# A change to a kernel

A Trainium2 kernel in Tile. Each change is traced through the code before it is run; then its result is given, and at the end why.

## The kernel

This version passes the check below. Parts that the changes do not touch are left out, as marked.

~~~python
from contextlib import ExitStack
import concourse.bass as bass
import concourse.tile as tile
from concourse import mybir
from concourse.masks import make_identity
from concourse._compat import with_exitstack
FP = mybir.dt.float32
AF = mybir.ActivationFunctionType
ALU = mybir.AluOpType
AX = mybir.AxisListType
PSUM = bass.MemoryType.PSUM
DRAM = bass.MemoryType.DRAM
P = 128
BK = 512
HEAD = 8
GRP = 4
SLOT = 32
KS = 16
I32 = mybir.dt.int32
FR = mybir.dt.float32r
MAX_LOGIT = 75
HI = -4096
def _cuts(n, w):
    return [(s, min(w, n - s)) for s in range(0, n, w)]
# ... lines 25 to 47 left out
):
    nc = tc.nc
    N, C = x.shape
    assert C == P
    HD = wq.shape[0]
    assert HD == C * HEAD
    KC = HD // P
    NG = C // GRP
    rows = _cuts(N, P)
    NT = len(rows)
    NF = N // P
    REM = N - NF * P
    cols = _cuts(N, BK)
    NC = len(cols)
    assert NC <= 6
    EPS = 1e-5
    const = ctx.enter_context(tc.tile_pool(name="const", bufs=1))
    keep = ctx.enter_context(tc.tile_pool(name="keep", bufs=1))
    dram = ctx.enter_context(tc.tile_pool(name="dram", bufs=1, space=DRAM))
    ident = const.tile([P, P], FP, name="ident")
    make_identity(nc, ident)
    ones = const.tile([P, P], FP, name="ones")
    nc.gpsimd.memset(ones, 1.0)
    eps = const.tile([P, 1], FP, name="eps")
    nc.gpsimd.memset(eps, EPS)
    x_sb = keep.tile([P, NT, C], FP, name="x_sb")
    deg = keep.tile([P, NT], FP, name="deg")
    nc.gpsimd.memset(deg, 1.0)
# ... lines 76 to 81 stand in the diff
    rowbase = keep.tile([P, NT], FP, name="rowbase")
    with tc.tile_pool(name="iotas", bufs=1) as ip:
        ri = ip.tile([P, N], I32, name="ri")
        nc.gpsimd.iota(ri, pattern=[[-1, N]], base=N, channel_multiplier=0)
        nc.vector.tensor_copy(revj, ri)
        bi = ip.tile([P, NT], I32, name="bi")
        nc.gpsimd.iota(bi, pattern=[[P, NT]], base=0, channel_multiplier=1)
        nc.vector.tensor_copy(rowbase, bi)
        nc.vector.tensor_scalar_mul(rowbase, rowbase, float(N))
    adj_flat = adj.rearrange("n m -> (n m)").rearrange("(e o) -> e o", o=1)
    def columns(pool, m, sz, t, idx, val):
        k = m.shape[1]
        f = pool.tile([P, k], FP, name="col_f")
        nc.vector.tensor_scalar(f[:sz], m[:sz], -1.0, float(N), ALU.mult, ALU.add)
        nc.vector.tensor_copy(idx[:sz], f[:sz])
        e = pool.tile([P, k], FP, name="ent_f")
        nc.vector.tensor_scalar(
            e[:sz], f[:sz], rowbase[:sz, t : t + 1], float(N * N - 1), ALU.add, ALU.min
        )
        at = pool.tile([P, k], I32, name="ent")
        nc.vector.tensor_copy(at[:sz], e[:sz])
        for i in range(k):
            nc.gpsimd.indirect_dma_start(
                out=val[:sz, i : i + 1],
                out_offset=None,
                in_=adj_flat,
                in_offset=bass.IndirectOffsetOnAxis(ap=at[:sz, i : i + 1], axis=0),
            )
        there = pool.tile([P, k], FP, name="there")
# ... lines 111 to 117 stand in the diff
        m = pool.tile([P, KS], FP, name="key_m")
        for i in range(0, KS, 8):
            if i:
                nc.vector.scalar_tensor_tensor(
                    key[:sz], key[:sz], m[:sz, i - 1 : i], key[:sz], ALU.is_lt, ALU.mult
                )
            nc.vector.max(m[:sz, i : i + 8], key[:sz])
        nc.vector.tensor_copy(last[:sz, t : t + 1], m[:sz, KS - 1 : KS])
        columns(pool, m, sz, t, nbr[:, t], nval[:, t])
    def load_rows(eng, dst, src):
        if NF:
            eng.dma_start(dst[:, :NF], src[: NF * P].rearrange("(t p) c -> p t c", p=P))
        if REM:
            eng.dma_start(dst[:REM, NF], src[NF * P :])
    def store_rows(eng, dst, src):
        if NF:
            eng.dma_start(dst[: NF * P].rearrange("(t p) c -> p t c", p=P), src[:, :NF])
        if REM:
            eng.dma_start(dst[NF * P :], src[:REM, NF])
    load_rows(nc.sync, x_sb, x)
    def row_of(pool, src, name):
        r = pool.tile([1, src.shape[0]], FP, name=name)
        nc.sync.dma_start(r, src.rearrange("(o c) -> o c", o=1))
        return r
    def column_of(pool, src, name):
        r = pool.tile([src.shape[0], 1], FP, name=name)
        nc.sync.dma_start(r, src.rearrange("(c o) -> c o", o=1))
        return r
    def transposed(pool, work, ps, src, name):
        r, c = src.shape
        nr, ncc = r // P, c // P
        nat = work.tile([P, nr, c], FP, name=f"{name}_nat", tag="w_nat")
        nc.sync.dma_start(nat, src.rearrange("(t p) c -> p t c", p=P))
        dst = pool.tile([P, ncc, r], FP, name=name)
# ... lines 152 to 160 left out
    def norm_relu(pool, ps, name):
# ... lines 162 to 165 left out
        for t, (_, sz) in enumerate(rows):
# ... lines 167 to 172 left out
        for t, (_, sz) in enumerate(rows):
# ... lines 174 to 178 left out
        for t0, tw in _cuts(NT, 4):
            pt = ps.tile([P, BK], FP, name="ln_ps", tag="tr")
            s0 = rows[t0][0]
# ... lines 182 to 189 left out
    with ExitStack() as ph:
        lp = ph.enter_context(tc.tile_pool(name="l0", bufs=1))
        ap = ph.enter_context(tc.tile_pool(name="l0_adj", bufs=3))
        tp = ph.enter_context(tc.tile_pool(name="l0_adjT", bufs=3))
        ps = ph.enter_context(tc.tile_pool(name="l0_ps", bufs=4, space=PSUM))
        pm = ph.enter_context(tc.tile_pool(name="l0_pm", bufs=2, space=PSUM))
# ... lines 196 to 198 left out
        for t, (r0, sz) in enumerate(rows):
# ... lines 200 to 202 left out
            at = tp.tile([P, NT, P], FP, name="a_tr")
            for m0, mw in _cuts(NT, 4):
                pt = ps.tile([P, 4, P], FP, name="a_ps", tag="tr")
                whole = sum(rows[m0 + m][1] == P for m in range(mw))
# ... lines 207 to 215 left out
                    nc.scalar.copy(at[:REM, NF, :sz], pt[:REM, whole, :sz])
            store_rows(nc.gpsimd, adjT[:, r0 : r0 + sz], at[:, :, :sz])
        h, hT = norm_relu(lp, ps, "0")
        dinv = lp.tile([P, NT], FP, name="dinv")
        nc.scalar.activation(dinv, deg, AF.Sqrt)
        nc.vector.tensor_scalar_add(dinv, dinv, 1e-8)
        nc.vector.reciprocal(dinv, dinv)
        fc = lp.tile([P, NT, C], FP, name="fc")
        for t, (r0, sz) in enumerate(rows):
            pf = pm.tile([P, C], FP, name="fc_ps", tag="mm")
            nc.tensor.matmul(pf[:sz], hT[:, r0 : r0 + sz], w0_sb, start=True, stop=False)
            nc.tensor.matmul(pf[:sz], ones[0:1, :sz], b0_sb, start=False, stop=True)
            nc.vector.tensor_scalar_mul(fc[:sz, t], pf[:sz], dinv[:sz, t : t + 1])
        for t, (r0, sz) in enumerate(rows):
            at = tp.tile([P, NT, P], FP, name="a_tr")
            load_rows(nc.sync, at[:, :, :sz], adjT[:, r0 : r0 + sz])
            po = pm.tile([P, C], FP, name="l0_o", tag="mm")
            for m, (_, mz) in enumerate(rows):
                nc.tensor.matmul(
                    po[:sz], at[:mz, m, :sz], fc[:mz, m], start=m == 0, stop=m == NT - 1
                )
            nc.vector.scalar_tensor_tensor(
                x_sb[:sz, t], po[:sz], dinv[:sz, t : t + 1], x_sb[:sz, t], ALU.mult, ALU.add
            )
    VW = HEAD + 1
    q_c = dram.tile([P, N + 1, HEAD], FP, name="q_c")
    k_c = dram.tile([P, N + 1, HEAD], FP, name="k_c")
    v_c = dram.tile([P, N + 1, VW], FP, name="v_c")
# ... lines 244 to 251 stand in the diff
            return [(0, n, sh, r)]
        return [(0, P - sh, sh, r), (P - sh, n, 0, r + 1)]
    def from_heads(eng, dst, src, d, t0, nt, n=P):
        for p0, p1, c, r in runs(d, t0, n):
            eng.dma_start(dst[p0:p1], src[c : c + p1 - p0, r : r + nt])
# ... lines 257 to 265 stand in the diff
        op = ph.enter_context(tc.tile_pool(name="l1o", bufs=2))
        ps = ph.enter_context(tc.tile_pool(name="l1p_ps", bufs=2, space=PSUM))
        pm = ph.enter_context(tc.tile_pool(name="l1p_pm", bufs=6, space=PSUM))
        def by_head(src, name, bound=None):
            nat = wk_pool.tile([P, KC, C], FP, name=f"{name}_nat", tag="w_nat")
            nc.sync.dma_start(nat, src.rearrange("(t p) c -> p t c", p=P))
            if bound is not None:
                sq = wk_pool.tile([P, KC, C], FP, name="sq")
                n2 = wk_pool.tile([P, KC], FP, name="n2")
                nc.vector.tensor_tensor(sq, nat, nat, ALU.mult)
                nc.vector.reduce_sum(n2, sq, axis=AX.X)
                nc.vector.tensor_reduce(bound, n2, axis=AX.X, op=ALU.max)
            dst = lp.tile([P, HEAD, C], FP, name=name)
            for i0, iw in _cuts(KC, 4):
                pt = ps.tile([P, BK], FP, name="w_ps", tag="tr")
                for i in range(iw):
                    nc.tensor.transpose(pt[:, i * P : (i + 1) * P], nat[:, i0 + i], ident)
                c0, cw = i0 * P // HEAD, iw * P // HEAD
                nc.vector.tensor_copy(
                    dst[:, :, c0 : c0 + cw],
                    pt[:, : iw * P].rearrange("p (c h) -> p h c", h=HEAD),
                )
            return dst
        wT = [
            by_head(w, f"wT{i}", top[:, i : i + 1] if i < 2 else None)
            for i, w in enumerate((wq, wk, wv))
        ]
        _, hT = norm_relu(lp, ps, "1")
        zero = lp.tile([P, VW], FP, name="zero")
        nc.gpsimd.memset(zero, 0.0)
        for dst in (q_c, k_c, v_c):
            nc.sync.dma_start(dst[:, N], zero[:, : dst.shape[2]])
        for c0, cw in cols:
            for i, (dst, wd) in enumerate(((q_c, HEAD), (k_c, HEAD), (v_c, VW))):
                ot = op.tile([P, BK, wd], FP, name=f"qkv{i}")
                if i == 2:
                    nc.gpsimd.memset(ot[:, :, HEAD:], 1.0)
                for e in range(HEAD):
                    pq = pm.tile([P, BK], FP, name="qkv_ps", tag="mm")
                    nc.tensor.matmul(
                        pq[:, :cw], wT[i][:, e], hT[:, c0 : c0 + cw], start=True, stop=True
                    )
                    scale = 0.5 * C**-0.5 if i == 0 else 1.0
                    if e % 2:
                        nc.scalar.mul(ot[:, :cw, e], pq[:, :cw], scale)
# ... lines 311 to 333 stand in the diff
                    f[e].bitcast(I32), raw.bitcast(I32), HI, None, ALU.bitwise_and
                )
# ... lines 336 to 527 stand in the diff
        g_l = ph.enter_context(tc.tile_pool(name="l1g_l", bufs=1, space=PSUM))
        g_t = ph.enter_context(tc.tile_pool(name="l1g_t", bufs=1, space=PSUM))
        g_o = ph.enter_context(tc.tile_pool(name="l1g_o", bufs=1, space=PSUM))
        q_f = dram.tile([N, P, HEAD], FP, name="q_f")
# ... lines 532 to 559 stand in the diff
            for r0, sz in rows:
                for src, dst in ((q_c, q_f), (k_c, k_f), (v_c, v_f)):
                    b = gw.tile([P, P, src.shape[2]], FP, name="bounce", tag="b")
                    nc.sync.dma_start(b[:, :sz], src[:, r0 : r0 + sz])
                    nc.sync.dma_start(dst[r0 : r0 + sz].rearrange("r c h -> c r h"), b[:, :sz])
        def flat(src):
            return src.rearrange("r c h -> (r c) h")
        with tc.For_i(0, heads) as d:
            nat = []
            for src in (q_f, k_f, v_f):
                a = gp.tile([P, NT, src.shape[2]], FP, name=f"g_nat{len(nat)}")
                f = flat(src)[bass.ds(d * N, N)]
                load_rows(nc.sync, a, f)
                nat.append(a)
            q, k, v = nat
            kT = gp.tile([HEAD, N], FP, name="g_kT")
            for t, (r0, sz) in enumerate(rows):
                pt = g_t.tile([P, BK], FP, name="g_tr", tag="tr")
                nc.tensor.transpose(pt[:HEAD, :sz], k[:sz, t], ident[:sz, :sz])
                nc.vector.tensor_copy(kT[:, r0 : r0 + sz], pt[:HEAD, :sz])
            o = gp.tile([P, NT, HEAD], FP, name="g_o")
            for t, (r0, sz) in enumerate(rows):
                an = gw.tile([P, N], FP, name="g_adj")
                nc.sync.dma_start(an[:sz], adj[r0 : r0 + sz])
                pt = g_t.tile([P, BK], FP, name="g_tr", tag="tr")
                nc.tensor.transpose(pt[:HEAD, :sz], q[:sz, t], ident[:sz, :sz])
                qT = gw.tile([HEAD, P], FP, name="g_qT")
                nc.vector.tensor_copy(qT[:, :sz], pt[:HEAD, :sz])
                pl = g_l.tile([P, NC, BK], FP, name="g_l")
                for c, (c0, cw) in enumerate(cols):
                    nc.tensor.matmul(
                        pl[:sz, c, :cw], qT[:, :sz], kT[:, c0 : c0 + cw], start=True, stop=True
                    )
                    nc.vector.tensor_tensor(
                        an[:sz, c0 : c0 + cw], an[:sz, c0 : c0 + cw], pl[:sz, c, :cw], ALU.add
                    )
                mx = gw.tile([P, 1], FP, name="g_mx")
                nc.vector.tensor_reduce(mx[:sz], an[:sz], axis=AX.X, op=ALU.max)
                nc.vector.tensor_scalar_mul(mx[:sz], mx[:sz], -2.0)
                nc.scalar.activation(an[:sz], an[:sz], AF.Exp, bias=mx[:sz], scale=2.0)
                po = g_o.tile([P, VW], FP, name="g_acc")
                for m, (m0, mz) in enumerate(rows):
                    pt = g_t.tile([P, BK], FP, name="g_tr", tag="tr")
                    nc.tensor.transpose(
                        pt[:mz, :sz], an[:sz, m0 : m0 + mz], ident[:sz, :sz]
                    )
                    pT = gw.tile([P, P], FP, name="g_pT")
                    nc.vector.tensor_copy(pT[:mz, :sz], pt[:mz, :sz])
                    nc.tensor.matmul(
                        po[:sz], pT[:mz, :sz], v[:mz, m], start=m == 0, stop=m == NT - 1
                    )
                rs = gw.tile([P, 1], FP, name="g_rs")
                nc.vector.reciprocal(rs[:sz], po[:sz, HEAD:])
                nc.vector.tensor_scalar_mul(o[:sz, t], po[:sz, :HEAD], rs[:sz])
            store_rows(nc.sync, flat(o_f)[bass.ds(d * N, N)], o)
        with tc.For_i(0, once):
            for r0, sz in rows:
# ... lines 617 to 645 stand in the diff
        ap = ph.enter_context(tc.tile_pool(name="l2_adj", bufs=4))
        ps = ph.enter_context(tc.tile_pool(name="l2_ps", bufs=2, space=PSUM))
        wnT = transposed(lp, wk_pool, ps, wn2, "wnT")
        wcT = transposed(lp, wk_pool, ps, wc2, "wcT")
        bias = column_of(lp, bn2, "bn2_sb")
        bc_sb = column_of(lp, bc2, "bc2_sb")
        g_sb = column_of(lp, gamma, "g_sb")
        be_sb = column_of(lp, beta, "be_sb")
        nc.vector.tensor_tensor(bias, bias, bc_sb, ALU.add)
        h, hT = norm_relu(lp, ps, "2")
        di = lp.tile([P, NT], FP, name="di")
        nc.vector.tensor_scalar(di, deg, 0.0, None, ALU.is_equal)
        nc.vector.tensor_tensor(di, di, deg, ALU.add)
        nc.vector.reciprocal(di, di)
        diB = lp.tile([P, N], FP, name="diB")
        for t, (r0, sz) in enumerate(rows):
            dg = lp.tile([P, P], FP, name="dg", tag="dg", bufs=2)
            nc.vector.tensor_scalar_mul(dg[:sz, :sz], ident[:sz, :sz], di[:sz, t : t + 1])
            pd = ps.tile([P, BK], FP, name="d_ps", tag="tr")
            nc.tensor.matmul(pd[:, :sz], ones[:sz], dg[:sz, :sz], start=True, stop=True)
            nc.scalar.copy(diB[:, r0 : r0 + sz], pd[:, :sz])
        ag = lp.tile([C, N], FP, name="ag")
        with tc.tile_pool(name="l2_pa", bufs=1, space=PSUM) as pa:
            pg = pa.tile([C, NC, BK], FP, name="pg")
            for t, (r0, sz) in enumerate(rows):
                a = ap.tile([P, N], FP, name="a2")
                nc.sync.dma_start(a[:sz], adj[r0 : r0 + sz])
# ... lines 673 to 708 left out
    with ExitStack() as ph:
        lp = ph.enter_context(tc.tile_pool(name="l3", bufs=1))
# ... lines 711 to 717 left out
        with tc.tile_pool(name="l3w", bufs=1) as wk_pool, tc.tile_pool(
            name="l3_pw", bufs=4, space=PSUM
        ) as ps, tc.tile_pool(name="l3_tab", bufs=4) as tp:
# ... lines 721 to 742 left out
        def gated(pool, t, sz, idx, val, k):
            g = pool.tile([P, k, 2 * C], FP, name="g")
            for i in range(k):
                nc.gpsimd.indirect_dma_start(
                    out=g[:sz, i],
                    out_offset=None,
                    in_=gate_d,
                    in_offset=bass.IndirectOffsetOnAxis(ap=idx[:sz, i : i + 1], axis=0),
# ... lines 751 to 763 left out
        with tc.tile_pool(name="l3_more", bufs=2) as mp, tc.tile_pool(
            name="l3_mps", bufs=1, space=PSUM
        ) as ps:
# ... lines 767 to 777 left out
            with tc.For_i(0, rounds):
                for t, (r0, sz) in enumerate(rows):
                    key = mp.tile([P, N], FP, name="key")
# ... lines 781 to 799 left out
        gp = ph.enter_context(tc.tile_pool(name="l3_g", bufs=4))
        sm = ph.enter_context(tc.tile_pool(name="l3_sm", bufs=2))
        ps = ph.enter_context(tc.tile_pool(name="l3_ps", bufs=3, space=PSUM))
        pm = ph.enter_context(tc.tile_pool(name="l3_pm", bufs=3, space=PSUM))
        for t, (r0, sz) in enumerate(rows):
            z = gated(gp, t, sz, nbr[:, t], nval[:, t], KS)
            pu = ps.tile([C, P], FP, name="sup_ps")
# ... lines 807 to 813 left out
            po = pm.tile([P, C], FP, name="l3_o")
# ... lines 815 to 847 left out
~~~

## The check

Each version is built for the chip and then run in the instruction-level simulator with its race detector on. The run must end, and the outputs must be finite and agree with the reference within bounds. A version can fail by a data race, a semaphore race, a deadlock, NaN or inf, wrong values, a read of memory that it has not written, or a refusal by the build. The simulator fills memory that was never written with NaN and refuses most reads of bytes that still belong to an earlier tile. Tile gives a tile its slot at its first write; tiles of one tag take their slots in the order in which the code first writes them, while other ready work may be reordered; a deadlock over slots is found when the kernel is built. The race detector takes semaphore waits and drains, with what follows from them, as order. Queue order serves between TensorE's matmuls and transposes, except in the row-tile case below; on another engine it does not order a compute instruction's write after an earlier compute instruction's read, whatever the distance. It also counts as data races, when nothing orders them, two engines on one PSUM bank and 32-partition quadrant, reads included; two matmuls from different row tiles of one tiling mode into one bank and quadrant; and two Pool instructions in which different Q7 cores both read or both write the same 16 partitions, the cores being counted from each operand's start partition. A wait on an engine's compute instruction covers its earlier compute instructions. Most reads of SBUF or PSUM bytes last written under another tensor's name are refused, padding included.

## Change 1, to the kernel above

~~~diff
--- before.py
+++ after.py
@@ -76,6 +76,7 @@
     adjT = dram.tile([N, N], FP, name="adjT")
     nbr = keep.tile([P, NT, KS], I32, name="nbr")
     nval = keep.tile([P, NT, KS], FP, name="nval")
+    nc.gpsimd.memset(nval, 0.0)
     last = keep.tile([P, NT], FP, name="last")
     nc.gpsimd.memset(last, 0.0)
     revj = keep.tile([P, N], FP, name="revj")
@@ -111,7 +112,7 @@
         nc.vector.tensor_scalar(there[:sz], m[:sz], 0.0, None, ALU.is_gt)
         nc.vector.tensor_tensor(val[:sz], val[:sz], there[:sz], ALU.mult)
     def neighbours(pool, big, t, sz, a):
-        key = big.tile([P, N], FP, name="key")
+        key = big.tile([P, N], FP, name="key", tag="big")
         nc.vector.scalar_tensor_tensor(
             key[:sz], a[:sz], 0.0, revj[:sz], ALU.not_equal, ALU.mult
         )
@@ -244,8 +245,10 @@
     o_c = dram.tile([P, N, HEAD], FP, name="o_c")
     KW = NF * P + P
     VT = GRP * NT * VW
-    kT_d = dram.tile([NG, P, KW], FP, name="kT_d")
-    v_d = dram.tile([NG, P, VT + GRP * SLOT], FP, name="v_d")
+    q_n = dram.tile([N, C, HEAD], FP, name="q_n")
+    kv_n = dram.tile([N + 1, C, 2 * HEAD], FP, name="kv_n")
+    more_n = dram.tile([N, C, VW], FP, name="more_n")
+    o_g = dram.tile([NG, P, GRP * NT * VW], FP, name="o_g")
     def runs(d, t0, n=P):
         sh, r = d * N % P, d * N // P + t0
         if sh + n <= P:
@@ -257,9 +260,9 @@
     def to_heads(eng, dst, src, d, t0, nt, n=P):
         for p0, p1, c, r in runs(d, t0, n):
             eng.dma_start(dst[c : c + p1 - p0, r : r + nt], src[p0:p1])
-    top = keep.tile([P, 3], FP, name="top")
-    amax = keep.tile([P, NT], FP, name="amax")
-    nc.gpsimd.memset(amax, 0.0)
+    top = keep.tile([P, 4], FP, name="top")
+    x1_d = dram.tile([P, NT * C], FP, name="x1_d")
+    nc.sync.dma_start(x1_d, x_sb.rearrange("p t c -> p (t c)"))
     with ExitStack() as ph:
         lp = ph.enter_context(tc.tile_pool(name="l1p", bufs=1))
         wk_pool = ph.enter_context(tc.tile_pool(name="l1w", bufs=2))
@@ -311,23 +314,48 @@
                     else:
                         nc.vector.tensor_scalar_mul(ot[:, :cw, e], pq[:, :cw], scale)
                 nc.sync.dma_start(dst[:, c0 : c0 + cw], ot[:, :cw])
+    def load_wo(lp, wk_pool, ps, tag):
+        wo_nat = wk_pool.tile([P, HD], FP, name="wo_nat", tag=tag)
+        nc.sync.dma_start(wo_nat, wo)
+        wo_h = wo_nat.rearrange("p (c k) -> p k c", k=HEAD)
+        woT = lp.tile([P, HEAD, C], FP, name="woT")
+        for k0, kw in _cuts(HEAD, 4):
+            pt = ps.tile([P, 4, C], FP, name="wo_ps", tag="tr")
+            for k in range(kw):
+                nc.tensor.transpose(pt[:, k], wo_h[:, k0 + k], ident)
+            nc.vector.tensor_copy(woT[:, k0 : k0 + kw], pt[:, :kw])
+        return woT
+    def project_out(op, ps, woT, t):
+        r0, sz = rows[t]
+        o = op.tile([P, P, HEAD], FP, name="o_cr", tag="tmp")
+        nc.sync.dma_start(o[:, :sz], o_c[:, r0 : r0 + sz])
+        yield
+        po = ps.tile([P, C], FP, name="l1_o", tag="tr")
+        for k in range(HEAD):
+            nc.tensor.matmul(
+                po[:sz], o[:, :sz, k], woT[:, k], start=k == 0, stop=k == HEAD - 1
+            )
+        nc.vector.tensor_tensor(x_sb[:sz, t], x_sb[:sz, t], po[:sz], ALU.add)
+        yield
+    NB = -(-N // BK)
+    BW = -(-N // NB // 2) * 2
+    blocks = _cuts(N, BW)
+    CH = 3
     with ExitStack() as ph:
-        nat = ph.enter_context(tc.tile_pool(name="l1_nat", bufs=1))
-        atp = ph.enter_context(tc.tile_pool(name="l1_atp", bufs=NF + 2))
-        arp = ph.enter_context(tc.tile_pool(name="l1_arp", bufs=2))
+        lp = ph.enter_context(tc.tile_pool(name="l1_c", bufs=1))
+        knp = ph.enter_context(tc.tile_pool(name="l1_kn", bufs=1))
         kp = ph.enter_context(tc.tile_pool(name="l1_k", bufs=2))
-        knp = ph.enter_context(tc.tile_pool(name="l1_kn", bufs=1))
-        vp = ph.enter_context(tc.tile_pool(name="l1_v", bufs=2))
-        qp = ph.enter_context(tc.tile_pool(name="l1_q", bufs=2))
-        lg = ph.enter_context(tc.tile_pool(name="l1_lg", bufs=5))
+        lg = ph.enter_context(tc.tile_pool(name="l1_lg", bufs=4))
+        big = ph.enter_context(tc.tile_pool(name="l1_big", bufs=3))
+        tm = ph.enter_context(tc.tile_pool(name="l1_tm", bufs=2))
         sm = ph.enter_context(tc.tile_pool(name="l1_sm", bufs=2))
-        ps_l = ph.enter_context(tc.tile_pool(name="l1_psl", bufs=3, space=PSUM))
+        ps_l = ph.enter_context(tc.tile_pool(name="l1_psl", bufs=2, space=PSUM))
         ps_o = ph.enter_context(tc.tile_pool(name="l1_pso", bufs=1, space=PSUM))
         ps_t = ph.enter_context(tc.tile_pool(name="l1_pst", bufs=1, space=PSUM))
-        LAG = 3
-        BY_POOL = (2, 5, 8, 12, 15, 18)
-        def split(raw, nt, name, his, los):
-            four = knp.tile([P, nt, GRP, 4, HEAD], FP, name=name)
+        LAG = 2
+        HT = 12
+        def split(raw, his, los):
+            four = knp.tile([P, HT, GRP, 4, HEAD], FP, name="four")[:, : raw.shape[2]]
             f = [four[:, :, :, e].rearrange("p t i k -> p i t k") for e in range(4)]
             for e in his:
                 nc.vector.tensor_scalar(
@@ -336,192 +364,279 @@
             for e in los:
                 nc.gpsimd.tensor_tensor(f[e], raw, f[his[0]], ALU.subtract)
             return four
-        def first_kv(g):
-            raw = knp.tile([P, GRP, NT, HEAD], FP, name="k_raw")
-            v = vp.tile([P, VT + GRP * SLOT], FP, name="v")
+        def prepare(g, got):
+            kraw = knp.tile([P, GRP, NT, HEAD], FP, name="k_raw")
+            qraw = knp.tile([P, GRP, NT, HEAD], FP, name="q_raw")
+            v = kp.tile([P, VT + GRP * SLOT], FP, name="v")
             rest = v[:, VT:].rearrange("p (i k) -> p i k", i=GRP)
             nc.gpsimd.memset(rest, 0.0)
             vm = v[:, :VT].rearrange("p (i t k) -> p i t k", i=GRP, k=VW)
             for i in range(GRP):
                 d = g * GRP + i
-                from_heads(nc.sync, raw[:, i], k_c, d, 0, NT)
+                from_heads(nc.sync, kraw[:, i], k_c, d, 0, NT)
+                from_heads(nc.sync, qraw[:, i], q_c, d, 0, NT)
                 from_heads(nc.sync, vm[:, i], v_c, d, 0, NT)
                 if REM:
                     o = rest[SLOT * i : SLOT * i + REM, i : i + 1, :VW]
                     from_heads(nc.sync, o, v_c, d, NF, 1, REM)
-            nc.sync.dma_start(v_d[g], v)
-            four = split(raw, NT, "k_four", (0, 1), (2, 3))
+            yield
             kT = kp.tile([P, KW], FR, name="kT")
+            qT = kp.tile([P, N], FR, name="qT")
+            got.append((kT, qT, v))
             nc.gpsimd.memset(kT[:, NF * P :].bitcast(FP), 0.0)
+            for raw, his, los, dst in ((kraw, (0, 1), (2, 3), kT), (qraw, (0, 2), (1, 3), qT)):
+                for m0, mw in _cuts(NT, 4):
+                    if m0 % HT == 0:
+                        four = split(raw[:, :, m0 : min(NT, m0 + HT)], his, los)
+                        yield
+                    pt = ps_t.tile([P, BK], FP, name="f_ps", tag="tr")
+                    for m in range(mw):
+                        mz = rows[m0 + m][1]
+                        nc.tensor.transpose(
+                            pt[:, m * P : m * P + mz],
+                            four[:mz, m0 % HT + m].rearrange("p i e k -> p (i e k)"),
+                            ident[:mz, :mz],
+                        )
+                    w = min(NF - m0, mw) * P
+                    if dst is qT:
+                        w = min(N - m0 * P, mw * P)
+                    nc.vector.tensor_copy(dst[:, m0 * P : m0 * P + w], pt[:, :w])
+                    if dst is kT and w < mw * P:
+                        for i in range(GRP):
+                            b = slice(SLOT * i, SLOT * (i + 1))
+                            o = NF * P + SLOT * i
+                            nc.vector.tensor_copy(kT[b, o : o + REM], pt[b, w : w + REM])
+                    yield
+        def sums(g, oT):
+            ro = lp.tile([P, NT, GRP, VW], FP, name="o_raw")
             for m0, mw in _cuts(NT, 4):
-                pt = ps_t.tile([P, BK], FP, name="k_ps", tag="tr")
+                pt = ps_t.tile([P, 4, GRP, SLOT], FP, name="o_ps", tag="tr")
                 for m in range(mw):
-                    mz = rows[m0 + m][1]
+                    r0, mz = rows[m0 + m]
                     nc.tensor.transpose(
-                        pt[:, m * P : m * P + mz],
-                        four[:mz, m0 + m].rearrange("p i e k -> p (i e k)"),
-                        ident[:mz, :mz],
+                        pt[:mz, m].rearrange("p i k -> p (i k)"), oT[:, r0 : r0 + mz], ident
                     )
                 w = min(NF - m0, mw)
-                nc.vector.tensor_copy(kT[:, m0 * P : (m0 + w) * P], pt[:, : w * P])
+                nc.vector.tensor_copy(ro[:, m0 : m0 + w], pt[:, :w, :, :VW])
                 if w < mw:
-                    for i in range(GRP):
-                        b = slice(SLOT * i, SLOT * (i + 1))
-                        o = NF * P + SLOT * i
-                        nc.vector.tensor_copy(kT[b, o : o + REM], pt[b, w * P : w * P + REM])
-            nc.sync.dma_start(kT_d[g], kT.bitcast(FP))
-            return kT, v
-        def next_kv(g):
-            kT = kp.tile([P, KW], FR, name="kT")
-            nc.sync.dma_start(kT.bitcast(FP), kT_d[g])
-            v = vp.tile([P, VT + GRP * SLOT], FP, name="v")
-            nc.sync.dma_start(v, v_d[g])
-            return kT, v
-        def load_group(g, b0_, sub):
-            kT, v = first_kv(g) if b0_ == 0 else next_kv(g)
-            nt = len(sub)
-            raw = qp.tile([P, GRP, nt, HEAD], FP, name="q_raw")
+                    nc.vector.tensor_copy(ro[:REM, NF], pt[:REM, w, :, :VW])
+                yield
+            flat = ro.rearrange("p t i k -> p (t i k)")
+            w = NF * GRP * VW
+            nc.sync.dma_start(o_g[g, :, :w], flat[:, :w])
+            if REM:
+                nc.sync.dma_start(o_g[g, :REM, w:], flat[:REM, w:])
+            yield
+        def by_node(g):
+            w = GRP * NT * HEAD
+            raws = big.tile([P, 2 * w + GRP * NT * VW], FP, name="n_raw", tag="big")
+            raw = [
+                raws[:, o : o + w].rearrange("p (i t k) -> p i t k", i=GRP, t=NT) for o in (0, w)
+            ]
+            vr = raws[:, 2 * w :].rearrange("p (i t k) -> p i t k", i=GRP, t=NT)
             for i in range(GRP):
-                from_heads(nc.sync, raw[:, i], q_c, g * GRP + i, b0_ // P, nt)
-            four = split(raw, nt, "q_four", (0, 2), (1, 3))
-            qT = qp.tile([P, BK], FR, name="qT")
-            pt = ps_t.tile([P, BK], FP, name="q_ps", tag="tr")
-            w = 0
-            for j, (_, sz) in enumerate(sub):
-                nc.tensor.transpose(
-                    pt[:, j * P : j * P + sz],
-                    four[:sz, j].rearrange("p i e k -> p (i e k)"),
-                    ident[:sz, :sz],
-                )
-                w += sz
-            nc.vector.tensor_copy(qT[:, :w], pt[:, :w])
-            return kT, v, qT
-        def attend(group, bw, at, at_rest):
-            kT, v, qT = group
-            acc = ps_o.tile([P, BK], FP, name="acc")
-            waiting = []
-            last_t = NF if REM else NF - 1
-            def times_values():
-                t, p = waiting.pop(0)
+                d = g * GRP + i
+                from_heads(nc.sync, raw[0][:, i], k_c, d, 0, NT)
+                from_heads(nc.sync, raw[1][:, i], q_c, d, 0, NT)
+                from_heads(nc.sync, vr[:, i], v_c, d, 0, NT)
+            yield
+            kv = lp.tile([P, NT, GRP, 2, HEAD], FP, name="n_kv")
+            qn = lp.tile([P, NT, GRP, HEAD], FP, name="n_q")
+            for dst, src in (
+                (kv[:, :, :, 0], raw[0]),
+                (kv[:, :, :, 1], vr[:, :, :, :HEAD]),
+                (qn, raw[1]),
+            ):
+                nc.gpsimd.tensor_copy(dst, src.rearrange("p i t k -> p t i k"))
+                yield
+            hs = slice(g * GRP, (g + 1) * GRP)
+            store_rows(
+                nc.sync,
+                kv_n[:N, hs].rearrange("n i k -> n (i k)"),
+                kv.rearrange("p t i e k -> p t (i e k)"),
+            )
+            store_rows(
+                nc.sync, q_n[:, hs].rearrange("n i k -> n (i k)"), qn.rearrange("p t i k -> p t (i k)")
+            )
+            yield
+        def search(t):
+            r0, sz = rows[t]
+            a = big.tile([P, N], FP, name="an", tag="big")
+            nc.sync.dma_start(a[:sz], adj[r0 : r0 + sz])
+            yield
+            neighbours(sm, big, t, sz, a)
+            yield
+        def from_neighbours(t):
+            r0, sz = rows[t]
+            q = tm.tile([P, C, HEAD], FP, name="c_q", tag="c_q", bufs=1)
+            nc.sync.dma_start(q[:sz], q_n[r0 : r0 + sz])
+            w = sm.tile([P, KS], FP, name="c_w")
+            nc.scalar.activation(w[:sz], nval[:sz, t], AF.Exp, scale=2.0)
+            nc.vector.tensor_scalar_add(w[:sz], w[:sz], -1.0)
+            acc = lp.tile([P, C, VW], FP, name="c_acc")
+            nc.gpsimd.memset(acc, 0.0)
+            S = 2
+            for s0 in range(0, KS, S):
+                kv = big.tile([P, S, C, 2, HEAD], FP, name="c_kv", tag="big")
+                for e in range(S):
+                    nc.gpsimd.indirect_dma_start(
+                        out=kv[:sz, e].rearrange("p c e k -> p (c e k)"),
+                        out_offset=None,
+                        in_=kv_n.rearrange("n c k -> n (c k)"),
+                        in_offset=bass.IndirectOffsetOnAxis(
+                            ap=nbr[:sz, t, s0 + e : s0 + e + 1], axis=0
+                        ),
+                    )
+                yield
+                c = sm.tile([P, S, C], FP, name="c_c")
+                for e in range(S):
+                    z = tm.tile([P, C, HEAD], FP, name="c_z", tag="tmp")
+                    nc.vector.tensor_tensor(z[:sz], kv[:sz, e, :, 0], q[:sz], ALU.mult)
+                    yield
+                    nc.vector.reduce_sum(c[:sz, e], z[:sz], axis=AX.X)
+                    yield
+                nc.scalar.activation(c[:sz], c[:sz], AF.Exp, scale=2.0)
+                yield
+                nc.vector.tensor_tensor(
+                    c[:sz], c[:sz], w[:sz, s0 : s0 + S, None].to_broadcast([sz, S, C]), ALU.mult
+                )
+                for e in range(S):
+                    z = tm.tile([P, C, HEAD], FP, name="c_z", tag="tmp")
+                    nc.vector.tensor_tensor(
+                        z[:sz],
+                        kv[:sz, e, :, 1],
+                        c[:sz, e, :, None].to_broadcast([sz, C, HEAD]),
+                        ALU.mult,
+                    )
+                    yield
+                    nc.vector.tensor_tensor(
+                        acc[:sz, :, :HEAD], acc[:sz, :, :HEAD], z[:sz], ALU.add
+                    )
+                    nc.vector.tensor_tensor(
+                        acc[:sz, :, HEAD], acc[:sz, :, HEAD], c[:sz, e], ALU.add
+                    )
+                    yield
+            nc.sync.dma_start(more_n[r0 : r0 + sz], acc[:sz])
+            yield
+        def normalise(g):
+            w = GRP * VW
+            ro = tm.tile([P, NT, GRP, VW], FP, name="r_raw", tag="tmp")
+            co = tm.tile([P, NT, GRP, VW], FP, name="r_more", tag="c_q", bufs=1)
+            flat = ro.rearrange("p t i k -> p (t i k)")
+            nc.sync.dma_start(flat[:, : NF * w], o_g[g, :, : NF * w])
+            if REM:
+                nc.sync.dma_start(flat[:REM, NF * w :], o_g[g, :REM, NF * w :])
+            hs = slice(g * GRP, (g + 1) * GRP)
+            load_rows(
+                nc.sync,
+                co.rearrange("p t i k -> p t (i k)"),
+                more_n[:, hs].rearrange("n i k -> n (i k)"),
+            )
+            yield
+            rs = sm.tile([P, NT, GRP], FP, name="r_rs")
+            on = lp.tile([P, GRP, NT, HEAD], FP, name="r_on")
+            for t0, nt, sz in ((0, NF, P), (NF, 1, REM)):
+                if not (nt and sz):
+                    continue
+                ts = slice(t0, t0 + nt)
+                nc.vector.tensor_tensor(ro[:sz, ts], ro[:sz, ts], co[:sz, ts], ALU.add)
+                nc.vector.reciprocal(rs[:sz, ts], ro[:sz, ts, :, HEAD])
+                nc.vector.tensor_tensor(
+                    on[:sz, :, ts].rearrange("p i t k -> p t i k"),
+                    ro[:sz, ts, :, :HEAD],
+                    rs[:sz, ts, :, None].to_broadcast([sz, nt, GRP, HEAD]),
+                    ALU.mult,
+                )
                 for i in range(GRP):
-                    o = (i * NT + t) * VW if t < NF else VT + SLOT * i
+                    to_heads(nc.sync, o_c, on[:sz, i, ts], g * GRP + i, t0, nt, sz)
+                yield
+        woT = load_wo(lp, big, ps_t, "big")
+        z = lp.tile([C, 2 * HEAD], FP, name="kv_z")
+        nc.gpsimd.memset(z, 0.0)
+        nc.sync.dma_start(kv_n[N], z)
+        beside = [(search(t), -1) for t in range(NT)]
+        beside += [(by_node(g), -1) for g in range(NG)]
+        beside += [(from_neighbours(t), -1) for t in range(NT)]
+        done = 0
+        for t, (r0, sz) in enumerate(rows):
+            need = min((((r0 + sz) * P - 1) // N) // GRP, NG - 1)
+            while done <= need:
+                beside.append((normalise(done), done))
+                done += 1
+            beside.append((project_out(tm, ps_t, woT, t), need))
+        def step(summed):
+            while beside and beside[0][1] < summed:
+                try:
+                    next(beside[0][0])
+                    return
+                except StopIteration:
+                    beside.pop(0)
+        def run(gen):
+            for _ in gen:
+                pass
+        items = [(t, i) for t in range(NF) for i in range(GRP)] + ([(NF, 0)] if REM else [])
+        chunks = [items[o : o + CH] for o, _ in _cuts(len(items), CH)]
+        last_t = items[-1][0]
+        def times_values(waiting, acc, v, bw):
+            chunk, p = waiting.pop(0)
+            for e, (t, i) in enumerate(chunk):
+                for j in [i] if t < NF else range(GRP):
+                    o = (j * NT + t) * VW if t < NF else VT + SLOT * j
                     nc.tensor.matmul(
-                        acc[SLOT * i : SLOT * (i + 1), :bw],
+                        acc[SLOT * j : SLOT * (j + 1), :bw],
                         v[:, o : o + SLOT],
-                        p[:, i if t < NF else 0, :bw],
+                        p[:, e, :bw],
                         start=t == 0,
                         stop=t == last_t,
                     )
-            for t in range(NF):
-                p = lg.tile([P, GRP, BK], FP, name="p")
-                for u in range(GRP // 2):
-                    s = ps_l.tile([P, 2, BK], FP, name="sT")
-                    for e in range(2):
-                        b = slice(SLOT * (2 * u + e), SLOT * (2 * u + e + 1))
+        got = []
+        run(prepare(0, got))
+        for g in range(NG):
+            kT, qT, v = got[-1]
+            oT_new = kp.tile([P, N], FP, name="oT", bufs=1)
+            soon = []
+            if g:
+                soon.append(sums_of_last)
+            if g + 1 < NG:
+                soon.append(prepare(g + 1, got))
+            n = 0
+            for b0_, bw in blocks:
+                acc = ps_o.tile([P, BK], FP, name="acc")
+                waiting = []
+                for chunk in chunks:
+                    s = ps_l.tile([P, CH, BK], FP, name="sT")
+                    for e, (t, i) in enumerate(chunk):
+                        b = slice(SLOT * i, SLOT * (i + 1)) if t < NF else slice(0, P)
                         nc.tensor.matmul(
                             s[:, e, :bw],
                             kT[b, t * P : (t + 1) * P],
-                            qT[b, :bw],
+                            qT[b, b0_ : b0_ + bw],
                             start=True,
                             stop=True,
                         )
-                    pu = p[:, 2 * u : 2 * u + 2, :bw]
-                    if t in BY_POOL:
-                        nc.scalar.activation(pu, s[:, :, :bw], AF.Exp, scale=2.0)
+                    p = lg.tile([P, CH, BW], FP, name="p")
+                    k = len(chunk)
+                    nc.scalar.activation(p[:, :k, :bw], s[:, :k, :bw], AF.Exp, scale=2.0)
+                    waiting.append((chunk, p))
+                    if len(waiting) > LAG:
+                        times_values(waiting, acc, v, bw)
+                    n += 1
+                    if n % 4 == 0 and soon:
+                        try:
+                            next(soon[0])
+                        except StopIteration:
+                            soon.pop(0)
                     else:
-                        nc.vector.tensor_tensor(
-                            pu,
-                            s[:, :, :bw],
-                            at[t][:, None, :bw].to_broadcast([P, 2, bw]),
-                            ALU.add,
-                        )
-                if t in BY_POOL:
-                    nc.gpsimd.tensor_tensor(
-                        p[:, :, :bw],
-                        p[:, :, :bw],
-                        at[t][:, None, :bw].to_broadcast([P, GRP, bw]),
-                        ALU.mult,
-                    )
-                else:
-                    nc.scalar.activation(p[:, :, :bw], p[:, :, :bw], AF.Exp, scale=2.0)
-                waiting.append((t, p))
-                while len(waiting) > LAG:
-                    times_values()
-            if REM:
-                s = ps_l.tile([P, 2, BK], FP, name="sT")
-                nc.tensor.matmul(
-                    s[:, 0, :bw], kT[:, NF * P :], qT[:, :bw], start=True, stop=True
-                )
-                p = lg.tile([P, GRP, BK], FP, name="p")
-                nc.vector.tensor_tensor(p[:, 0, :bw], s[:, 0, :bw], at_rest[:, :bw], ALU.add)
-                nc.scalar.activation(p[:, 0, :bw], p[:, 0, :bw], AF.Exp, scale=2.0)
-                waiting.append((NF, p))
-            while waiting:
-                times_values()
-            return acc
-        def normalise(g, sub, bw, acc):
-            oT = sm.tile([P, BK], FP, name="oT")
-            nc.vector.tensor_copy(oT[:, :bw], acc[:, :bw])
-            pt = ps_t.tile([P, BK // P, GRP, SLOT], FP, name="o_ps", tag="tr")
-            on = sm.tile([P, GRP, BK // P, HEAD], FP, name="on")
-            rs = sm.tile([P, BK // P, GRP], FP, name="rs")
-            for j, (r0, sz) in enumerate(sub):
-                nc.tensor.transpose(
-                    pt[:sz, j].rearrange("p i k -> p (i k)"),
-                    oT[:, j * P : j * P + sz],
-                    ident,
-                )
-            whole = sum(sz == P for _, sz in sub)
-            for j0, nj, sz in ((0, whole, P), (whole, len(sub) - whole, REM)):
-                if not nj:
-                    continue
-                js = slice(j0, j0 + nj)
-                nc.vector.reciprocal(rs[:sz, js], pt[:sz, js, :, HEAD])
-                nc.vector.tensor_tensor(
-                    on[:sz, :, js].rearrange("p i j k -> p j i k"),
-                    pt[:sz, js, :, :HEAD],
-                    rs[:sz, js, :, None].to_broadcast([sz, nj, GRP, HEAD]),
-                    ALU.mult,
-                )
-                for i in range(GRP):
-                    to_heads(
-                        nc.sync, o_c, on[:sz, i, js], g * GRP + i, sub[j0][0] // P, nj, sz
-                    )
-        step = 0
-        for b0_, bw in cols:
-            sub = [(r0, sz) for r0, sz in rows if b0_ <= r0 < b0_ + bw]
-            at = []
-            for t in range(NF):
-                a = atp.tile([P, BK], FP, name="at")
-                nc.sync.dma_start(a[:, :bw], adjT[t * P : (t + 1) * P, b0_ : b0_ + bw])
-                if t in BY_POOL:
-                    nc.scalar.activation(a[:, :bw], a[:, :bw], AF.Exp, scale=2.0)
-                at.append(a)
-            at_rest = None
-            if REM:
-                at_rest = arp.tile([P, BK], FP, name="at_rest")
-                nc.gpsimd.memset(at_rest, 0.0)
-                for i in range(GRP):
-                    nc.sync.dma_start(
-                        at_rest[SLOT * i : SLOT * i + REM, :bw], adjT[NF * P :, b0_ : b0_ + bw]
-                    )
-            group = load_group(0, b0_, sub)
-            for g in range(NG):
-                if g + 1 < NG:
-                    after = load_group(g + 1, b0_, sub)
-                acc = attend(group, bw, at, at_rest)
-                normalise(g, sub, bw, acc)
-                group = after
-                if step % 8 == 4 and step // 8 < NT:
-                    r0, sz = rows[step // 8]
-                    a = nat.tile([P, N], FP, name="an")
-                    nc.sync.dma_start(a[:sz], adj[r0 : r0 + sz])
-                    nc.vector.tensor_reduce(
-                        amax[:sz, r0 // P : r0 // P + 1], a[:sz], axis=AX.X, op=ALU.max,
-                        apply_absolute_value=True,
-                    )
-                    neighbours(sm, nat, r0 // P, sz, a)
-                step += 1
+                        step(g)
+                while waiting:
+                    times_values(waiting, acc, v, bw)
+                nc.vector.tensor_copy(oT_new[:, b0_ : b0_ + bw], acc[:, :bw])
+            for gen in soon:
+                run(gen)
+            sums_of_last = sums(g, oT_new)
+        run(sums_of_last)
+        for gen, _ in beside:
+            run(gen)
     with ExitStack() as ph:
         gp = ph.enter_context(tc.tile_pool(name="l1g", bufs=1))
         gw = ph.enter_context(tc.tile_pool(name="l1g_w", bufs=2))
@@ -532,28 +647,36 @@
         k_f = dram.tile([N, P, HEAD], FP, name="k_f")
         v_f = dram.tile([N, P, VW], FP, name="v_f")
         o_f = dram.tile([N, P, HEAD], FP, name="o_f")
-        nc.vector.tensor_reduce(
-            top[:, 2:3], amax, axis=AX.X, op=ALU.max, apply_absolute_value=True
-        )
+        vals = nval.rearrange("p t k -> p (t k)")
+        nc.vector.tensor_reduce(top[:, 2:3], vals, axis=AX.X, op=ALU.max)
+        nc.vector.tensor_reduce(top[:, 3:4], vals, axis=AX.X, op=ALU.min)
+        nc.vector.tensor_scalar_mul(top[:, 3:4], top[:, 3:4], -1.0)
+        more_than = gp.tile([P, 1], FP, name="more_than")
+        nc.vector.tensor_reduce(more_than, last, axis=AX.X, op=ALU.max)
+        nc.vector.tensor_tensor(top[:, 3:4], top[:, 3:4], more_than, ALU.max)
         pt = g_t.tile([P, BK], FP, name="g_tr", tag="tr")
-        nc.tensor.transpose(pt[:3, :P], top, ident)
-        t3 = gp.tile([3, 1], FP, name="top3")
-        nc.vector.tensor_reduce(t3, pt[:3, :P], axis=AX.X, op=ALU.max)
+        nc.tensor.transpose(pt[:4, :P], top, ident)
+        t4 = gp.tile([4, 1], FP, name="top4")
+        nc.vector.tensor_reduce(t4, pt[:4, :P], axis=AX.X, op=ALU.max)
         pt = g_t.tile([P, BK], FP, name="g_tr", tag="tr")
-        nc.tensor.transpose(pt[:1, :3], t3, ident[:3, :3])
-        bnd = gp.tile([1, 4], FP, name="bound")
-        nc.vector.tensor_copy(bnd[:, :3], pt[:1, :3])
-        nc.vector.tensor_tensor(bnd[:, 3:], bnd[:, 0:1], bnd[:, 1:2], ALU.mult)
-        nc.scalar.activation(bnd[:, 3:], bnd[:, 3:], AF.Sqrt)
+        nc.tensor.transpose(pt[:1, :4], t4, ident[:4, :4])
+        bnd = gp.tile([1, 6], FP, name="bound")
+        nc.vector.tensor_copy(bnd[:, :4], pt[:1, :4])
+        nc.vector.tensor_tensor(bnd[:, 4:5], bnd[:, 0:1], bnd[:, 1:2], ALU.mult)
+        nc.scalar.activation(bnd[:, 4:5], bnd[:, 4:5], AF.Sqrt)
         nc.vector.tensor_scalar(
             bnd[:, 2:3], bnd[:, 2:3], -2.0, float(MAX_LOGIT), ALU.mult, ALU.add
         )
         nc.vector.scalar_tensor_tensor(
-            bnd[:, 3:], bnd[:, 3:], HEAD * C * C**-0.5, bnd[:, 2:3], ALU.mult, ALU.is_le
+            bnd[:, 4:5], bnd[:, 4:5], HEAD * C * C**-0.5, bnd[:, 2:3], ALU.mult, ALU.is_le
         )
+        nc.vector.tensor_scalar(bnd[:, 5:6], bnd[:, 3:4], 0.0, None, ALU.is_le)
+        nc.vector.tensor_tensor(bnd[:, 4:5], bnd[:, 4:5], bnd[:, 5:6], ALU.mult)
         flag = gp.tile([1, 2], I32, name="flag")
-        nc.vector.tensor_scalar(flag[:, 0:1], bnd[:, 3:], -1.0, 1.0, ALU.mult, ALU.add)
-        nc.vector.tensor_scalar(flag[:, 1:2], bnd[:, 3:], -float(C), float(C), ALU.mult, ALU.add)
+        nc.vector.tensor_scalar(flag[:, 0:1], bnd[:, 4:5], -1.0, 1.0, ALU.mult, ALU.add)
+        nc.vector.tensor_scalar(
+            flag[:, 1:2], bnd[:, 4:5], -float(C), float(C), ALU.mult, ALU.add
+        )
         once = nc.values_load(flag[:, 0:1], min_val=0, max_val=1)
         heads = nc.values_load(flag[:, 1:2], min_val=0, max_val=C)
         with tc.For_i(0, once):
@@ -617,29 +740,11 @@
                 b = gw.tile([P, P, HEAD], FP, name="bounce", tag="b")
                 nc.sync.dma_start(b[:, :sz], o_f[r0 : r0 + sz].rearrange("r c h -> c r h"))
                 nc.sync.dma_start(o_c[:, r0 : r0 + sz], b[:, :sz])
-    with ExitStack() as ph:
-        lp = ph.enter_context(tc.tile_pool(name="l1q", bufs=1))
-        op = ph.enter_context(tc.tile_pool(name="l1qo", bufs=3))
-        ps = ph.enter_context(tc.tile_pool(name="l1q_ps", bufs=2, space=PSUM))
-        pm = ph.enter_context(tc.tile_pool(name="l1q_pm", bufs=4, space=PSUM))
-        wo_nat = lp.tile([P, HD], FP, name="wo_nat")
-        nc.sync.dma_start(wo_nat, wo)
-        wo_h = wo_nat.rearrange("p (c k) -> p k c", k=HEAD)
-        woT = lp.tile([P, HEAD, C], FP, name="woT")
-        for k0, kw in _cuts(HEAD, 4):
-            pt = ps.tile([P, 4, C], FP, name="wo_ps", tag="tr")
-            for k in range(kw):
-                nc.tensor.transpose(pt[:, k], wo_h[:, k0 + k], ident)
-            nc.vector.tensor_copy(woT[:, k0 : k0 + kw], pt[:, :kw])
-        for t, (r0, sz) in enumerate(rows):
-            o = op.tile([P, P, HEAD], FP, name="o_cr")
-            nc.sync.dma_start(o[:, :sz], o_c[:, r0 : r0 + sz])
-            po = pm.tile([P, C], FP, name="l1_o", tag="mm")
-            for k in range(HEAD):
-                nc.tensor.matmul(
-                    po[:sz], o[:, :sz, k], woT[:, k], start=k == 0, stop=k == HEAD - 1
-                )
-            nc.vector.tensor_tensor(x_sb[:sz, t], x_sb[:sz, t], po[:sz], ALU.add)
+            nc.sync.dma_start(x_sb.rearrange("p t c -> p (t c)"), x1_d)
+            woT = load_wo(gp, gp, g_t, "wo")
+            for t in range(NT):
+                for _ in project_out(gw, g_t, woT, t):
+                    pass
     with ExitStack() as ph:
         lp = ph.enter_context(tc.tile_pool(name="l2", bufs=1))
         wk_pool = ph.enter_context(tc.tile_pool(name="l2w", bufs=2))
~~~

### Trace

1. Hunks in order.
 - `nval` gets a Pool memset to 0.
 - `key` moves to tag `big`.
 - DRAM `kT_d`, `v_d` go; `q_n`, `kv_n`, `more_n`, `o_g` come.
 - `top` widens to 4, `amax` goes, and `x1_d` receives a copy of `x_sb`.
 - `load_wo` and `project_out` become helpers. `blocks` and `CH = 3` are new, as are the pools `l1_c`, `l1_kn`, `l1_k`, `l1_lg`, `l1_big`, `l1_tm`.
 - `split` works in pieces of `HT = 12`.
 - `prepare`, `sums`, `by_node`, `search`, `from_neighbours`, `normalise` become generators. The list `beside` runs through `step`, and the list `soon` runs every fourth chunk.
 - The bound in layer 1's fallback gains a fourth value.
 - The old output phase is replaced by `project_out`; a redo stands inside `For_i(0, once)`.

2. Shapes. N is not printed. `assert NC <= 6` and the old `BY_POOL` up to 18 suggest about 2,700; N = 2708 is used as the working value. Then NF = 21, REM = 20, NT = 22, NG = 32, NB = 6. `BW` = 226*2 = 452, so the blocks are five of 452 and one of 448, all even.

3. PSUM in the main phase: `sT` is [P, 3, 512] fp32, 3 banks times 2 = 6; `acc` 1; tag `tr` 1. Total 8, which fits. `o_ps` is 4*4*32 = 512 words, one bank.

4. SBUF, in bytes per partition.
 - `l1_c`: 3168 + 5632 + 2816 + 4608 + 2816 + 4096 + 64 = 23200.
 - `l1_kn`: 2816 + 2816 + 6144 = 11776.
 - `l1_k`: 2*(3680 + 11264 + 10832) + 10832 = 62384.
 - `l1_lg`: 4*5424 = 21696.
 - `l1_big`: the largest is `c_kv`, 2*128*16*4 = 16384, times 3 = 49152.
 - `l1_tm`: 8192 + 4096 = 12288. `l1_sm`: 2*1760 = 3520.
 - Sum 184016. Printed `keep` tiles: 11264 + 1408 + 1408 + 10832 + 3*88 + 16 = 25192. `const`: 1028.
 - Total 210236, against about 208 KiB usable in the Trainium skill's SBUF page. It fits by about 2,600 before small padding and any tile in an omitted line.

5. Scores. There are 21*4 + 1 = 85 items, so 29 chunks, the last being only `(21, 0)`. Could two row tiles meet in one bank? `s[:, e]` puts each `e` in its own bank, and a slot's reuse follows the activation that reads it. Closed. In `times_values` the largest `o` for t < NF is (66 + 20)*9 = 774, plus 32 is 806 of 920, in bounds. For t = 21, `VT + 32*j` lies in the zeroed `rest`. Quadrants of `acc` each get `start` at t = 0.

6. `prepare`. `m0` runs 0, 4, ..., 20; `m0 % HT == 0` at 0 and 12, so pieces of 12 and 10 tiles. At m0 = 20, kT copies 128 columns and then four 20-column blocks at matching partitions. qT takes min(148, 256) = 148 columns, all written by two transposes of 128 and 20. Closed.

7. `oT` has one slot. Its next tile is first written at the end of block 0, after n = 29. Are the reads of the old tile traced by then? `sums` reads it in its first 6 `next` calls, at n = 4, ..., 24. They are, so no slot cycle forms.

8. `from_neighbours`. An absent neighbour gives index N. `kv_n[N]` is zeroed by `nc.sync.dma_start(kv_n[N], z)` and `kv_n` has N + 1 rows. Its weight is exp(0) - 1 with `nval` zeroed by `there`. The other rows come from `by_node`, traced first. The `ALU.mult` operands are SBUF fp32. Closed.

9. `normalise(g)` reads `o_g[g]`, which only `sums(g)` writes. When is each traced? At the end of group g comes `sums_of_last = sums(g, oT_new)`, which only creates the generator. In group g+1 it enters `soon`, and `next(soon[0])` runs only where `n % 4 == 0`. Its six tile pieces go at n = 4 to 24, and the stores `nc.sync.dma_start(o_g[g, :, :w], flat[:, :w])` at n = 28.

10. What holds `normalise` back? `beside.append((normalise(done), done))` and `while beside and beside[0][1] < summed`, called as `step(g)`. In group g, `normalise(g - 1)` satisfies g - 1 < g from n = 1 on. The guard therefore admits it before the store of step 9. The question is whether the queue is ever that far along.

11. Count of `beside` yields. `search`: 2*22 = 44. `by_node`: 5*32 = 160. `from_neighbours`: 8*10 + 1 = 81, times 22 = 1782. Together 1986 before the first `normalise`. StopIteration pops inside `step` without using up a turn.

12. Turns. Each group has 6*29 = 174 chunks. `soon` takes 8 calls for `sums` and 18 for `prepare`, so 148 turns remain; group 0 has no `sums` and leaves 156. After group 12: 156 + 12*148 = 1932. In group 13 the first 54 turns finish the 1986, and 94 remain.

13. Queue in group 13. `need` for t = 7 is (131071 // 2708) // 4 = 12, and for t = 8 it is (147455 // 2708) // 4 = 13. Entries tagged up to 12 are `normalise(0..12)`, 3 turns each = 39, and `project_out` for t = 0 to 7, 2 turns each = 16. That is 55, within 94. `normalise(12)` comes well past n = 28 of group 13, so its data is stored. Then `(normalise(13), 13)` stands in front and 13 < 13 is false, so it waits.

14. Group 14, first chunk: n = 1, `n % 4` is 1, so `step(14)`; 13 < 14 holds. The first `next` of `normalise(13)` traces `nc.sync.dma_start(flat[:, : NF * w], o_g[g, :, : NF * w])` on `o_g[13]`. `sums(13)` has not begun; its store is traced at n = 28. Could dependency tracking repair this? It follows traced order: the load precedes the store, so the later store waits for the load. The load reads DRAM that nothing has written, on every schedule.

15. What follows: `ro` holds unwritten bytes, `ro + co` is taken, then the reciprocal, and `o_c` is stored. The same happens for later groups once the queue waits at the guard: after group 13 only 140 - 55 = 85 turns remain in all, so every group catches up at once. The exact group depends on N; for an N near this one the catch-up still comes, since total turns are about 4700 against 2126 yields.

16. Remaining places. The fourth bound `max(-min, last)` selects the fallback for negative or too many neighbours; column 4 of `top` is written before the transpose. The fallback restores `x_sb` from `x1_d`, but it is conditional and comes after the bad read. Pool memsets and copies start at partition 0, so the cores' shares agree.

17. Weighing. Space is tight but adds up, and banks, slots and indices close. The certain fault is the off-by-one between `step(g)` and the deferred `sums(g - 1)`: `o_g[13]` is loaded before any write. The forecast is a read of never-written memory; the same bytes, filled with NaN, could also be reported as NaN on the way.

Verdict before the run: it reads memory that it has not written, or goes out of bounds (chance of passing: 6 in 100).

### Result

The version read memory that it had not written, or went out of bounds.

~~~text
RuntimeError: Attempt to read data for sbuf tensor x_sb_72 (id: 9) accessed memory that's partially uninitialized
~~~

## Trying a fix

The message names an SBUF tensor, `x_sb_72` (id 9), partially uninitialized; it is not `o_g`. `load_rows(nc.sync, x_sb, x)` fills all partitions only for tiles below `NF`, and `x_sb[:REM, NF]` for the last. The layer 0 update writes only `x_sb[:sz, t]`. The new line `nc.sync.dma_start(x1_d, x_sb.rearrange("p t c -> p (t c)"))` reads all 128 partitions of tile `NF`, so partitions from `REM` up were never written. The backup has to move only the N real rows, both ways. `x1_d` as [N, C] with `store_rows` and `load_rows` does so without filling padding. Steps 9 to 14 hold a second unwritten read, of `o_g`, which this earlier one hides: `step(g)` admits `normalise(g - 1)` before `sums(g - 1)` is traced. A bound one group lower, kept at least 0, closes it.

~~~diff
--- before.py
+++ after.py
@@ -262,6 +262,6 @@
             eng.dma_start(dst[c : c + p1 - p0, r : r + nt], src[p0:p1])
     top = keep.tile([P, 4], FP, name="top")
-    x1_d = dram.tile([P, NT * C], FP, name="x1_d")
-    nc.sync.dma_start(x1_d, x_sb.rearrange("p t c -> p (t c)"))
+    x1_d = dram.tile([N, C], FP, name="x1_d")
+    store_rows(nc.sync, x1_d, x_sb)
     with ExitStack() as ph:
         lp = ph.enter_context(tc.tile_pool(name="l1p", bufs=1))
@@ -628,5 +628,5 @@
                             soon.pop(0)
                     else:
-                        step(g)
+                        step(max(g - 1, 0))
                 while waiting:
                     times_values(waiting, acc, v, bw)
@@ -741,5 +741,5 @@
                 nc.sync.dma_start(b[:, :sz], o_f[r0 : r0 + sz].rearrange("r c h -> c r h"))
                 nc.sync.dma_start(o_c[:, r0 : r0 + sz], b[:, :sz])
-            nc.sync.dma_start(x_sb.rearrange("p t c -> p (t c)"), x1_d)
+            load_rows(nc.sync, x_sb, x1_d)
             woT = load_wo(gp, gp, g_t, "wo")
             for t in range(NT):
~~~

The backup and its restore now touch only written rows. During group g the queue admits tags up to g - 2, whose sums were drained at the end of group g - 1; entries tagged -1 still run from group 0, and the final loop follows `run(sums_of_last)`. No SBUF or PSUM tile grows. The remaining risk is a race or wrong value in the new main phase, which the early stop hid; its slots and indices appear to close. Chance of passing: 80 in 100.

The patched version passed the check.

The run confirms that the patched version passes; it was not run on a chip. The `x_sb` read is removed, not only hidden. `step(max(g - 1, 0))` closes the early `o_g` load by the code, but no run tested that line alone. Work tagged g - 1 is no longer traced within group g, and at N = 2708 tag 30 joins tag 31 in waiting for the final loop. Raising the bound once `sums` is exhausted would keep more of the change's interleaving.

## Why change 1 failed

The deciding rule, that unwritten memory may as a rule not be read, is the check's. Before the change no printed line read the padding of `x_sb`: the old output phase, like layer 0, added into `x_sb[:sz, t]`. The new copy is unconditional and stands before the layer 1 projections and attention.

On a chip this failure would be harmless by the printed code: the stray bytes go to `x1_d` and, in the fallback, back to the same padding of `x_sb`, while the printed consumers of that padding's block stop at `:sz`. Only the checker objects (not run).

The trace in hindsight. Right outcome, wrong cause: steps 9 to 14 decided on `o_g[13]`, while the message names `x_sb`. Step 1 listed that "`x1_d` receives a copy of `x_sb`", but no step tested its extent. Step 16 looked only at the restore. Step 1 is also wrong, without effect on the verdict, in calling all the listed pools new: `l1_kn`, `l1_k` and `l1_lg` stood in the kernel before the change.

Step 17 is false: "The certain fault is the off-by-one". The full-tile `x_sb` copy is also certain when `REM` is not 0, and is met earlier.

The recount at N = 2708 holds: 1986 yields before `normalise`, 1932 turns after group 12, 94 left, 55 admitted. That size is an inference; step 4 also left omitted tiles open. The `o_g` fault is real by the code at that size, but no run showed it: the failing run stopped before it, and the patched version does not have it. That the build accepted the kernel, space and slots included, was settled by the failing run already.

To carry over. When a change adds a whole-tile read, such as a save, of a buffer filled by row tiles, compare the extent of the read with what the loads and updates wrote in the last partial tile, before studying later schedules.
